# A change to a kernel

A Trainium2 kernel in Tile. Each change is traced through the code before it is run; then its result is given, and at the end why.

## The inputs

From the reference program:

~~~python
kernel_name = 'mk_adj_preln_d2_adj_256_8f8e17'
def setup_inputs(seed: int = 0):
    np.random.seed(seed)
    _w = jnp.asarray
    def _rec_inputs():
        import jax
        import jax.numpy as jnp
        _gk = jax.random.key(seed)
        x = -0.0005207 + 1.001 * jax.random.normal(jax.random.fold_in(_gk, 1), (8, 2048, 256), jnp.float32)
        _w = (1.0 + jnp.arange(2048, dtype=jnp.float32)) ** -0.5
        _w = _w / _w.mean()
        _pij = jnp.clip(0.0078125 * _w[:, None] * _w[None, :], 0.0, 1.0)
        _a = jax.random.uniform(jax.random.fold_in(_gk, 2), (2048, 2048)) < _pij
        adj = _a.astype(jnp.int32)
        return x, adj
    x, adj = _rec_inputs()
    def _L0_gnn_setup():
        import jax, jax.numpy as jnp
        import numpy as np
        import math
        CHUNK = 256
        NUM_HEADS = 4
        EPS = 1e-05
        key = jax.random.key(seed)
        ks = jax.random.split(key, 12)
        B, N, F = (4, 2048, 256)
        x = jax.random.normal(ks[0], (B, N, F), dtype=jnp.float32)
        adj_matrix = jax.random.randint(ks[1], (N, N), 0, 2, dtype=jnp.int32)
        s = 1.0 / math.sqrt(F)
        Wq = jax.random.normal(ks[2], (F, F), dtype=jnp.float32) * s
        bq = jnp.zeros((F,), dtype=jnp.float32)
        Wk = jax.random.normal(ks[3], (F, F), dtype=jnp.float32) * s
        bk = jnp.zeros((F,), dtype=jnp.float32)
        Wv = jax.random.normal(ks[4], (F, F), dtype=jnp.float32) * s
        bv = jnp.zeros((F,), dtype=jnp.float32)
        Wo = jax.random.normal(ks[5], (F, F), dtype=jnp.float32) * s
        bo = jnp.zeros((F,), dtype=jnp.float32)
        gamma = jnp.ones((F,), dtype=jnp.float32)
        beta = jnp.zeros((F,), dtype=jnp.float32)
        return {'x': x, 'adj_matrix': adj_matrix, 'Wq': Wq, 'bq': bq, 'Wk': Wk, 'bk': bk, 'Wv': Wv, 'bv': bv, 'Wo': Wo, 'bo': bo, 'gamma': gamma, 'beta': beta}
    _L0_gnn_all = _L0_gnn_setup()
    _L0_gnn_in = {k: v for k, v in _L0_gnn_all.items() if k in ('Wq', 'bq', 'Wk', 'bk', 'Wv', 'bv', 'Wo', 'bo', 'gamma', 'beta', )}
    del _L0_gnn_all
    def _L1_gnn_setup():
        import jax, jax.numpy as jnp
        import numpy as np
        IN_F = 256
        OUT_F = 256
        ALPHA = 0.01
        NEG_INF = -1000000000.0
        key = jax.random.key(seed)
        k_inp, k_adj, k_W, k_a = jax.random.split(key, 4)
        inp = jax.random.normal(k_inp, (8, 2048, IN_F), dtype=jnp.float32)
        adj = jax.random.randint(k_adj, (2048, 2048), 0, 2, dtype=jnp.int32)
        gain = 1.414
        lim_W = gain * np.sqrt(6.0 / (IN_F + OUT_F))
        W = jax.random.uniform(k_W, (IN_F, OUT_F), minval=-lim_W, maxval=lim_W, dtype=jnp.float32)
        lim_a = gain * np.sqrt(6.0 / (2 * OUT_F + 1))
        a = jax.random.uniform(k_a, (2 * OUT_F, 1), minval=-lim_a, maxval=lim_a, dtype=jnp.float32)
        return {'inp': inp, 'adj': adj, 'W': W, 'a': a}
    _L1_gnn_all = _L1_gnn_setup()
    _L1_gnn_in = {k: v for k, v in _L1_gnn_all.items() if k in ('W', 'a', )}
    del _L1_gnn_all
    return {
        "x": x,
        "adj": adj,
        "L0_gnn_Wq": _L0_gnn_in["Wq"],
        "L0_gnn_bq": _L0_gnn_in["bq"],
        "L0_gnn_Wk": _L0_gnn_in["Wk"],
        "L0_gnn_bk": _L0_gnn_in["bk"],
        "L0_gnn_Wv": _L0_gnn_in["Wv"],
        "L0_gnn_bv": _L0_gnn_in["bv"],
        "L0_gnn_Wo": _L0_gnn_in["Wo"],
        "L0_gnn_bo": _L0_gnn_in["bo"],
        "L0_gnn_gamma": _L0_gnn_in["gamma"],
        "L0_gnn_beta": _L0_gnn_in["beta"],
        "L1_gnn_W": _L1_gnn_in["W"],
        "L1_gnn_a": _L1_gnn_in["a"],
    }
~~~

## The kernel

This version passes the check below.

~~~python
from contextlib import ExitStack
import concourse.bass as bass
import concourse.tile as tile
from concourse import mybir
from concourse.masks import make_identity
from concourse._compat import with_exitstack
F32 = mybir.dt.float32
BF16 = mybir.dt.bfloat16
I32 = mybir.dt.int32
I8 = mybir.dt.int8
AF = mybir.ActivationFunctionType
ALU = mybir.AluOpType
AX = mybir.AxisListType
PSUM = bass.MemoryType.PSUM
P = 128
EPS = 1e-5
HEADS = 4
CHUNK = 256
CLIP = 10.0
SLOPE = 0.01
SHIFT = 30.0
@with_exitstack
def gnn_two_layers(
    ctx: ExitStack,
    tc: tile.TileContext,
    x: bass.AP,
    adj: bass.AP,
    wq: bass.AP,
    bq: bass.AP,
    wk: bass.AP,
    bk: bass.AP,
    wv: bass.AP,
    bv: bass.AP,
    wo: bass.AP,
    bo: bass.AP,
    gamma: bass.AP,
    beta: bass.AP,
    w1: bass.AP,
    a1: bass.AP,
    out: bass.AP,
):
    nc = tc.nc
    B, N, F = x.shape
    FC = F // P
    DH = F // HEADS
    NP = HEADS // 2
    NT = N // P
    NB = 512
    TB = NB // P
    NNB = N // NB
    NCH = N // CHUNK
    KT = CHUNK // P
    SC = float(DH) ** 0.5
    assert F == 256 and DH == 64 and N % NB == 0 and KT == 2
    const = ctx.enter_context(tc.tile_pool(name="const", bufs=1))
    xpool = ctx.enter_context(tc.tile_pool(name="xpool", bufs=2))
    small = ctx.enter_context(tc.tile_pool(name="small", bufs=4))
    ps = ctx.enter_context(tc.tile_pool(name="ps", bufs=2, space=PSUM))
    def ps_s():
        return ps.tile([P, 2, 512], F32, tag="s", name="ps_s")
    def ps_m():
        return ps.tile([P, 512], F32, tag="m", name="ps_m", bufs=4)
    nc.scalar.preload_act_table_set("natural_log_exp_and_others")
    ident = const.tile([P, P], F32, name="ident")
    make_identity(nc, ident)
    ident_b = const.tile([P, P], BF16, name="ident_b")
    nc.vector.tensor_copy(ident_b, ident)
    neghalf = const.tile([P, TB], F32, name="neghalf")
    nc.gpsimd.memset(neghalf, -0.5)
    negshift = const.tile([P, 1], F32, name="negshift")
    nc.gpsimd.memset(negshift, -SHIFT)
    ones = const.tile([P, DH], F32, name="ones")
    nc.gpsimd.memset(ones, 1.0)
    def row_bcast(pool, src, name):
        t = pool.tile([P, F], F32, name=name)
        nc.sync.dma_start(t, bass.AP(tensor=src.tensor, offset=src.offset, ap=[[0, P], [1, F]]))
        return t
    def column(src, name):
        t = const.tile([P, FC], F32, name=name)
        nc.sync.dma_start(t, src.rearrange("(c p) -> p c", p=P))
        return t
    def load_x(b, nb, tag, bufs):
        t = xpool.tile([P, TB, F], F32, tag=tag, name=tag, bufs=bufs)
        nc.sync.dma_start(t, x[b, nb * NB:(nb + 1) * NB, :].rearrange("(t p) f -> p t f", p=P))
        return t
    bq_c = column(bq, "bq_c")
    bk_c = column(bk, "bk_c")
    bv_r = row_bcast(const, bv, "bv_r")
    wqT = const.tile([P, FC, F], F32, name="wqT")
    wkT = const.tile([P, FC, F], F32, name="wkT")
    wvT = const.tile([P, FC, F], F32, name="wvT")
    woT = const.tile([P, FC, F], F32, name="woT")
    w1s = const.tile([P, FC, F + 2], F32, name="w1s")
    bounds = [const.tile([P, NT, NB], I8, name=f"bound{nb}") for nb in range(NNB)]
    lone = const.tile([P, NT], F32, name="lone")
    g = const.tile([P, NT, F + 1], F32, name="g")
    nc.gpsimd.memset(g[:, :, F:F + 1], 1.0)
    with tc.tile_pool(name="setup", bufs=2) as setup:
        for w, wT in ((wq, wqT), (wk, wkT), (wv, wvT), (wo, woT)):
            raw = setup.tile([P, FC, F], F32, tag="raw", name="raw")
            nc.sync.dma_start(raw, w.rearrange("(c p) f -> p c f", p=P))
            pt = ps_m()
            for di in range(FC):
                for do in range(FC):
                    k = di * FC + do
                    nc.tensor.transpose(pt[:, k * P:(k + 1) * P], raw[:, do, di * P:(di + 1) * P], ident)
            nc.vector.tensor_copy(wT.rearrange("p c f -> p (c f)"), pt)
        for t in range(NT):
            rows = setup.tile([P, N], I32, tag="rows", name="rows", bufs=3)
            nc.sync.dma_start(rows, adj[t * P:(t + 1) * P, :])
            z = setup.tile([P, N], BF16, tag="z", name="z")
            nc.vector.tensor_scalar(z, rows, 0.0, None, op0=ALU.is_equal)
            junk = setup.tile([P, N], BF16, tag="junk", name="junk", bufs=1)
            nc.scalar.activation(junk, z, AF.Copy, accum_out=lone[:, t:t + 1])
            dst = bounds[t // TB]
            for half in range(NT // 8):
                pt = ps.tile([P, 8, P], BF16, tag="m", name="ps_z", bufs=4)
                for k in range(8):
                    m = half * 8 + k
                    nc.tensor.transpose(pt[:, k, :], z[:, m * P:(m + 1) * P], ident_b)
                nc.vector.tensor_scalar(
                    dst[:, half * 8:(half + 1) * 8, (t % TB) * P:(t % TB + 1) * P], pt,
                    -2.0 * CLIP * SC, CLIP * SC, op0=ALU.mult, op1=ALU.add,
                )
        nc.vector.tensor_scalar(lone, lone, float(N), None, op0=ALU.is_equal)
        nc.sync.dma_start(w1s[:, :, 0:F], w1.rearrange("(c p) f -> p c f", p=P))
        for i in range(2):
            a_r = row_bcast(setup, a1[i * F:(i + 1) * F, 0], f"a{i}_r")
            for c in range(FC):
                prod = setup.tile([P, F], F32, tag="prod", name="prod")
                nc.vector.scalar_tensor_tensor(
                    prod, w1s[:, c, 0:F], 1.0, a_r, op0=ALU.mult, op1=ALU.mult,
                    accum_out=w1s[:, c, F + i:F + i + 1],
                )
    work = ctx.enter_context(tc.tile_pool(name="work", bufs=2, reuse_waits="tile"))
    bo_r = row_bcast(const, bo, "bo_r")
    gamma_r = row_bcast(const, gamma, "gamma_r")
    beta_r = row_bcast(const, beta, "beta_r")
    def norm_stats(t4, keep=False):
        stats = small.tile([P, TB, 6], F32, tag="stats", name="stats")
        mv = small.tile([P, TB, 2], F32, tag="mv", name="mv")
        for t in range(TB):
            nc.vector.bn_stats(stats[:, t, :], t4[:, t, :])
            nc.vector.bn_aggr(mv[:, t, :], stats[:, t, :])
        ve = small.tile([P, TB], F32, tag="ve", name="ve")
        nc.vector.tensor_scalar_add(ve, mv[:, :, 1], EPS)
        tag, bufs = ("krn", 2 * NNB) if keep else ("rn", 4)
        rn = small.tile([P, 2, TB], F32, tag=tag, name=tag, bufs=bufs)
        nc.gpsimd.tensor_tensor(rn[:, 0, :], ve, neghalf, op=ALU.pow)
        nc.vector.scalar_tensor_tensor(
            rn[:, 1, :], mv[:, :, 0], -1.0, rn[:, 0, :], op0=ALU.mult, op1=ALU.mult
        )
        return mv, rn
    def norm_relu(dst, src, rn, t):
        nc.scalar.activation(dst, src, AF.Relu, bias=rn[:, 1, t:t + 1], scale=rn[:, 0, t:t + 1])
    def normed_transposed(t4, rn, sums=None):
        hT = work.tile([P, FC, NB], F32, tag="hT", name="hT")
        pts = [ps_m() for _ in range(FC)]
        for t in range(TB):
            hn = work.tile([P, F], F32, tag="hn", name="hn", bufs=3)
            norm_relu(hn, t4[:, t, :], rn, t)
            for c in range(FC):
                nc.tensor.transpose(pts[c][:, t * P:(t + 1) * P], hn[:, c * P:(c + 1) * P], ident)
        if sums is None:
            nc.vector.tensor_copy(hT[:, 0, :], pts[0])
            nc.scalar.activation(hT[:, 1, :], pts[1], AF.Copy)
        else:
            for c in range(FC):
                nc.scalar.activation(hT[:, c, :], pts[c], AF.Copy, accum_out=sums[:, c:c + 1])
        return hT
    def project_qkv(hT, nb, q, k, v):
        cols = slice(nb * NB, (nb + 1) * NB)
        for w, b_c, dst in ((wqT, bq_c, q), (wkT, bk_c, k)):
            for do in range(FC):
                pp = ps_m()
                for di in range(FC):
                    nc.tensor.matmul(
                        pp, w[:, di, do * P:(do + 1) * P], hT[:, di, :], start=di == 0, stop=di == FC - 1
                    )
                nc.scalar.activation(dst[do][:, cols], pp, AF.Identity, bias=b_c[:, do:do + 1])
        for t2 in range(TB // 2):
            pp = ps_m()
            for i in range(2):
                t = 2 * t2 + i
                for di in range(FC):
                    nc.tensor.matmul(
                        pp[:, i * F:(i + 1) * F], hT[:, di, t * P:(t + 1) * P], wvT[:, di, :],
                        start=di == 0, stop=di == FC - 1,
                    )
            t0 = nb * TB + 2 * t2
            nc.vector.tensor_tensor(
                v[:, t0:t0 + 2, :], pp.rearrange("p (i f) -> p i f", i=2),
                bv_r[:, None, :].to_broadcast([P, 2, F]), op=ALU.add,
            )
    def logits(q, k, p, nb, mt):
        s = ps_s()
        for i in range(2):
            nc.tensor.matmul(
                s[:, i, :], k[p][i * DH:(i + 1) * DH, mt * P:(mt + 1) * P],
                q[p][i * DH:(i + 1) * DH, nb * NB:(nb + 1) * NB], start=True, stop=True,
            )
        e = work.tile([P, 2, NB], F32, tag="e", name="e", bufs=6)
        nc.vector.scalar_tensor_tensor(
            e, s, -CLIP * SC, bounds[nb][:, mt, :][:, None, :].to_broadcast([P, 2, NB]),
            op0=ALU.max, op1=ALU.min,
        )
        nc.scalar.activation(e, e, AF.Exp, scale=1.0 / SC)
        return e
    def mix(v, es, ctxT, p, j):
        both = work.tile([P, 2, NB], F32, tag="both", name="both")
        nc.gpsimd.tensor_tensor(both, es[0], es[1], op=ALU.add)
        num = ps_m()
        for kt in range(KT):
            for i in range(2):
                h = 2 * p + i
                nc.tensor.matmul(
                    num[i * DH:(i + 1) * DH, :], v[:, j * KT + kt, h * DH:(h + 1) * DH], es[kt][:, i, :],
                    start=kt == 0, stop=kt == KT - 1,
                )
        total = ps_m()
        for i in range(2):
            nc.tensor.matmul(total[i * DH:(i + 1) * DH, :], ones, both[:, i, :], start=True, stop=True)
        rz = work.tile([P, NB], F32, tag="rz", name="rz")
        nc.scalar.activation(rz, total, AF.Ln)
        nc.scalar.activation(rz, rz, AF.Exp, scale=-1.0)
        if j == 0:
            nc.vector.tensor_tensor(ctxT[:, p, :], num, rz, op=ALU.mult)
        else:
            nc.vector.tensor_tensor(rz, num, rz, op=ALU.mult)
            nc.gpsimd.tensor_tensor(ctxT[:, p, :], ctxT[:, p, :], rz, op=ALU.add)
    def finish_layer0(x4, rn0, ctxT):
        o4 = work.tile([P, TB, F], F32, tag="o4", name="o4", bufs=1)
        for t2 in range(TB // 2):
            pp = ps_m()
            for i in range(2):
                t = 2 * t2 + i
                for c in range(FC):
                    nc.tensor.matmul(
                        pp[:, i * F:(i + 1) * F], ctxT[:, c, t * P:(t + 1) * P], woT[:, c, :],
                        start=c == 0, stop=c == FC - 1,
                    )
            nc.vector.tensor_tensor(
                o4[:, 2 * t2:2 * t2 + 2, :], pp.rearrange("p (i f) -> p i f", i=2),
                bo_r[:, None, :].to_broadcast([P, 2, F]), op=ALU.add,
            )
        for t in range(TB):
            hn = work.tile([P, F], F32, tag="hn", name="hn", bufs=3)
            norm_relu(hn, x4[:, t, :], rn0, t)
            nc.gpsimd.tensor_tensor(o4[:, t, :], o4[:, t, :], hn, op=ALU.add)
        mv, rn = norm_stats(o4)
        for t in range(TB):
            o = o4[:, t, :]
            nc.vector.scalar_tensor_tensor(o, o, mv[:, t, 0:1], gamma_r, op0=ALU.subtract, op1=ALU.mult)
            nc.vector.scalar_tensor_tensor(o, o, rn[:, 0, t:t + 1], beta_r, op0=ALU.mult, op1=ALU.add)
        nc.gpsimd.tensor_tensor(x4, x4, o4, op=ALU.add)
    def start_layer1(x4, nb, sd, sums):
        _, rn = norm_stats(x4)
        hT = normed_transposed(x4, rn, sums[:, nb, :])
        for i in range(TB):
            t = nb * TB + i
            pp = ps_m()[:, 0:F + 2]
            for di in range(FC):
                nc.tensor.matmul(
                    pp, hT[:, di, i * P:(i + 1) * P], w1s[:, di, :], start=di == 0, stop=di == FC - 1
                )
            nc.scalar.activation(g[:, t, 0:F], pp[:, 0:F], AF.Copy)
            nc.vector.tensor_copy(sd[:, :, t], pp[:, F:F + 2])
    def layer1(b, xs, sd, sums):
        hsum = small.tile([P, FC], F32, tag="hsum", name="hsum")
        nc.vector.tensor_reduce(hsum, sums.rearrange("p n c -> p c n"), AX.X, ALU.add)
        pm = ps_m()[:, 0:F]
        for c in range(FC):
            nc.tensor.matmul(
                pm, hsum[:, c:c + 1].to_broadcast([P, P]), w1s[:, c, 0:F], start=c == 0, stop=c == FC - 1
            )
        mean = work.tile([P, F], F32, tag="mean", name="mean", bufs=1)
        nc.scalar.activation(mean, pm, AF.Relu, scale=1.0 / N)
        cd = small.tile([P, 2, NT], F32, tag="cd", name="cd", bufs=2)
        nc.scalar.activation(cd[:, 0, :], sd[:, 1, :], AF.Exp)
        nc.scalar.activation(cd[:, 1, :], sd[:, 1, :], AF.Exp, scale=SLOPE, bias=negshift)
        src = work.tile([P, N], F32, tag="src", name="src", bufs=1)
        for c4 in range(NNB):
            pt = ps_m()
            for i in range(TB):
                t = TB * c4 + i
                nc.tensor.transpose(
                    pt[:, i * P:(i + 1) * P], sd[:, 0, t:t + 1].to_broadcast([P, P]), ident
                )
            nc.scalar.activation(
                src[:, c4 * NB:(c4 + 1) * NB], pt, AF.Exp, scale=1.0 - SLOPE, bias=negshift
            )
        for nb in range(NNB):
            if nb % 2 == 0:
                accs = [a[:, i, :] for a in (ps_s(), ps_s()) for i in range(2)]
            else:
                accs = [ps_m() for _ in range(TB)]
            for j2 in range(NT // 2):
                w = work.tile([P, 2, NB], F32, tag="e", name="w", bufs=6)
                for i in range(2):
                    j = 2 * j2 + i
                    nc.vector.tensor_scalar(
                        w[:, i, :], src[:, nb * NB:(nb + 1) * NB], cd[:, 0, j:j + 1], cd[:, 1, j:j + 1],
                        op0=ALU.mult, op1=ALU.max,
                    )
                nc.vector.scalar_tensor_tensor(
                    w, bounds[nb][:, 2 * j2:2 * j2 + 2, :], 0.0, w, op0=ALU.is_gt, op1=ALU.mult
                )
                for i in range(2):
                    j = 2 * j2 + i
                    for t in range(TB):
                        nc.tensor.matmul(
                            accs[t][:, 0:F + 1], w[:, i, t * P:(t + 1) * P], g[:, j, :],
                            start=j == 0, stop=j == NT - 1,
                        )
            x4 = xs[nb]
            for t in range(TB):
                acc = accs[t]
                rz = small.tile([P, 1], F32, tag="rz1", name="rz1")
                nc.vector.tensor_scalar(rz, acc[:, F:F + 1], 1e-37, None, op0=ALU.max)
                nc.vector.reciprocal(rz, rz)
                r = work.tile([P, F], F32, tag="r", name="r", bufs=2)
                nc.scalar.activation(r, acc[:, 0:F], AF.Relu, scale=rz)
                nc.vector.scalar_tensor_tensor(
                    r, mean, lone[:, nb * TB + t:nb * TB + t + 1], r, op0=ALU.mult, op1=ALU.add
                )
                nc.gpsimd.tensor_tensor(x4[:, t, :], x4[:, t, :], r, op=ALU.add)
            nc.sync.dma_start(out[b, nb * NB:(nb + 1) * NB, :].rearrange("(t p) f -> p t f", p=P), x4)
    def project(b):
        q = [work.tile([P, N], F32, tag=f"q{i}", name=f"q{i}", bufs=1) for i in range(NP)]
        k = [work.tile([P, N], F32, tag=f"k{i}", name=f"k{i}", bufs=1) for i in range(NP)]
        v = work.tile([P, NT, F], F32, tag="v", name="v", bufs=1)
        rns = []
        for nb in range(NNB):
            x4 = load_x(b, nb, "xp", 2)
            _, rn = norm_stats(x4, keep=True)
            project_qkv(normed_transposed(x4, rn), nb, q, k, v)
            rns.append(rn)
        return q, k, v, rns
    qkv = project(0)
    for b in range(B):
        q, k, v, rns = qkv
        sd = small.tile([P, 2, NT], F32, tag="sd", name="sd", bufs=2)
        sums = small.tile([P, NNB, FC], F32, tag="sums", name="sums", bufs=2)
        xs = []
        for nb in range(NNB):
            ctxT = work.tile([P, NP, NB], F32, tag="ctx", name="ctxT")
            ahead = None
            for p in range(NP):
                for j in range(NCH):
                    es = [logits(q, k, p, nb, j * KT + kt) for kt in range(KT)]
                    if ahead is not None:
                        mix(v, ahead[2], ctxT, *ahead[:2])
                    ahead = (p, j, es)
            mix(v, ahead[2], ctxT, *ahead[:2])
            xs.append(load_x(b, nb, "x", NNB))
            finish_layer0(xs[nb], rns[nb], ctxT)
            start_layer1(xs[nb], nb, sd, sums)
        if b + 1 < B:
            qkv = project(b + 1)
        layer1(b, xs, sd, sums)
_INS = [
    "x", "adj", "L0_gnn_Wq", "L0_gnn_bq", "L0_gnn_Wk", "L0_gnn_bk", "L0_gnn_Wv", "L0_gnn_bv",
    "L0_gnn_Wo", "L0_gnn_bo", "L0_gnn_gamma", "L0_gnn_beta", "L1_gnn_W", "L1_gnn_a",
]
def kernel(**inputs):
    import numpy as _np
    import concourse.bacc as _bacc
    import concourse.tile as _tile
    from concourse import mybir as _mybir
    from concourse.bass_utils import run_bass_kernel_spmd as _run
    nc = _bacc.Bacc("TRN2", target_bir_lowering=False, num_devices=1)
    arrays, args = {}, []
    for name in _INS:
        a = _np.ascontiguousarray(inputs[name])
        arrays[f"in_{name}_dram"] = a
        args.append(nc.dram_tensor(f"in_{name}_dram", a.shape, _mybir.dt.from_np(a.dtype), kind="ExternalInput").ap())
    shape = tuple(arrays["in_x_dram"].shape)
    args.append(nc.dram_tensor("out_0_dram", shape, F32, kind="ExternalOutput").ap())
    with _tile.TileContext(nc) as tc:
        gnn_two_layers(tc, *args)
    r = _run(nc, [arrays], core_ids=[0])
    return r.results[0]["out_0_dram"]
~~~

## The check

Each version is built for the chip and then run in the instruction-level simulator with its race detector on. The run must end, and the outputs must be finite and agree with the reference within bounds. A version can fail by a data race, a semaphore race, a deadlock, NaN or inf, wrong values, a read of memory that it has not written, or a refusal by the build. The simulator fills memory that was never written with NaN and refuses most reads of bytes that still belong to an earlier tile. Tile gives a tile its slot at its first write; tiles of one tag take their slots in the order in which the code first writes them, while other ready work may be reordered; a deadlock over slots is found when the kernel is built.

## Change 1, to the kernel above

~~~diff
--- before.py
+++ after.py
@@ -136,102 +136,167 @@
     bo_r = row_bcast(const, bo, "bo_r")
     gamma_r = row_bcast(const, gamma, "gamma_r")
     beta_r = row_bcast(const, beta, "beta_r")
-    def norm_stats(t4, keep=False):
-        stats = small.tile([P, TB, 6], F32, tag="stats", name="stats")
-        mv = small.tile([P, TB, 2], F32, tag="mv", name="mv")
-        for t in range(TB):
-            nc.vector.bn_stats(stats[:, t, :], t4[:, t, :])
-            nc.vector.bn_aggr(mv[:, t, :], stats[:, t, :])
+    def norm_stats(t4, mv, tiles):
+        for t in tiles:
+            stats = small.tile([P, 6], F32, tag="stats", name="stats")
+            nc.vector.bn_stats(stats, t4[:, t, :])
+            nc.vector.bn_aggr(mv[:, t, :], stats)
+    def norm_power(mv, rn):
         ve = small.tile([P, TB], F32, tag="ve", name="ve")
         nc.vector.tensor_scalar_add(ve, mv[:, :, 1], EPS)
-        tag, bufs = ("krn", 2 * NNB) if keep else ("rn", 4)
-        rn = small.tile([P, 2, TB], F32, tag=tag, name=tag, bufs=bufs)
         nc.gpsimd.tensor_tensor(rn[:, 0, :], ve, neghalf, op=ALU.pow)
+    def norm_shift(mv, rn):
         nc.vector.scalar_tensor_tensor(
             rn[:, 1, :], mv[:, :, 0], -1.0, rn[:, 0, :], op0=ALU.mult, op1=ALU.mult
         )
+    def norm_tiles(tag, bufs):
+        mv = small.tile([P, TB, 2], F32, tag="mv", name="mv")
+        rn = small.tile([P, 2, TB], F32, tag=tag, name=tag, bufs=bufs)
         return mv, rn
-    def norm_relu(dst, src, rn, t):
-        nc.scalar.activation(dst, src, AF.Relu, bias=rn[:, 1, t:t + 1], scale=rn[:, 0, t:t + 1])
-    def normed_transposed(t4, rn, sums=None):
-        hT = work.tile([P, FC, NB], F32, tag="hT", name="hT")
-        pts = [ps_m() for _ in range(FC)]
+    def normed(t4, rn, t2):
+        hn = work.tile([P, 2, F], F32, tag="hn", name="hn", bufs=3)
+        for i in range(2):
+            t = 2 * t2 + i
+            nc.scalar.activation(
+                hn[:, i, :], t4[:, t, :], AF.Relu, bias=rn[:, 1, t:t + 1], scale=rn[:, 0, t:t + 1]
+            )
+        return hn
+    def transposed(hns, c):
+        pt = ps_m()
         for t in range(TB):
-            hn = work.tile([P, F], F32, tag="hn", name="hn", bufs=3)
-            norm_relu(hn, t4[:, t, :], rn, t)
+            nc.tensor.transpose(pt[:, t * P:(t + 1) * P], hns[t // 2][:, t % 2, c * P:(c + 1) * P], ident)
+        return pt
+    class Projection:
+        def __init__(self, b):
+            self.b = b
+            self.q = self.k = self.v = None
+            self.x, self.mv, self.rn, self.hns, self.hT = {}, {}, {}, {}, {}
+        def load(self, nb):
+            self.x[nb] = load_x(self.b, nb, "xp", 2)
+            self.mv[nb], self.rn[nb] = norm_tiles("krn", 2 * NNB)
+        def stats(self, nb, tiles):
+            norm_stats(self.x[nb], self.mv[nb], tiles)
+            if tiles[-1] == TB - 1:
+                norm_power(self.mv[nb], self.rn[nb])
+        def shift(self, nb):
+            norm_shift(self.mv[nb], self.rn[nb])
+        def norm(self, nb, t2):
+            self.hns.setdefault(nb, []).append(normed(self.x[nb], self.rn[nb], t2))
+        def turn(self, nb, c):
+            if c == 0:
+                self.hT[nb] = work.tile([P, FC, NB], F32, tag="hT", name="hT")
+            pt = transposed(self.hns[nb], c)
+            if c == 0:
+                nc.vector.tensor_copy(self.hT[nb][:, 0, :], pt)
+            else:
+                nc.scalar.activation(self.hT[nb][:, 1, :], pt, AF.Copy)
+        def tiles(self):
+            self.q = [work.tile([P, N], F32, tag=f"q{i}", name=f"q{i}", bufs=1) for i in range(NP)]
+            self.k = [work.tile([P, N], F32, tag=f"k{i}", name=f"k{i}", bufs=1) for i in range(NP)]
+        def qk(self, nb):
+            cols = slice(nb * NB, (nb + 1) * NB)
+            for w, b_c, dst in ((wqT, bq_c, self.q), (wkT, bk_c, self.k)):
+                for do in range(FC):
+                    pp = ps_m()
+                    for di in range(FC):
+                        nc.tensor.matmul(
+                            pp, w[:, di, do * P:(do + 1) * P], self.hT[nb][:, di, :],
+                            start=di == 0, stop=di == FC - 1,
+                        )
+                    nc.scalar.activation(dst[do][:, cols], pp, AF.Identity, bias=b_c[:, do:do + 1])
+        def values(self, nb):
+            if self.v is None:
+                self.v = work.tile([P, NT, F], F32, tag="v", name="v", bufs=1)
+            for t2 in range(TB // 2):
+                pp = ps_m()
+                for i in range(2):
+                    t = 2 * t2 + i
+                    for di in range(FC):
+                        nc.tensor.matmul(
+                            pp[:, i * F:(i + 1) * F], self.hT[nb][:, di, t * P:(t + 1) * P], wvT[:, di, :],
+                            start=di == 0, stop=di == FC - 1,
+                        )
+                t0 = nb * TB + 2 * t2
+                nc.vector.tensor_tensor(
+                    self.v[:, t0:t0 + 2, :], pp.rearrange("p (i f) -> p i f", i=2),
+                    bv_r[:, None, :].to_broadcast([P, 2, F]), op=ALU.add,
+                )
+        def ready(self, nb):
+            self.load(nb)
+            self.stats(nb, range(TB))
+            self.shift(nb)
+            for t2 in range(TB // 2):
+                self.norm(nb, t2)
             for c in range(FC):
-                nc.tensor.transpose(pts[c][:, t * P:(t + 1) * P], hn[:, c * P:(c + 1) * P], ident)
-        if sums is None:
-            nc.vector.tensor_copy(hT[:, 0, :], pts[0])
-            nc.scalar.activation(hT[:, 1, :], pts[1], AF.Copy)
-        else:
-            for c in range(FC):
-                nc.scalar.activation(hT[:, c, :], pts[c], AF.Copy, accum_out=sums[:, c:c + 1])
-        return hT
-    def project_qkv(hT, nb, q, k, v):
-        cols = slice(nb * NB, (nb + 1) * NB)
-        for w, b_c, dst in ((wqT, bq_c, q), (wkT, bk_c, k)):
-            for do in range(FC):
-                pp = ps_m()
-                for di in range(FC):
+                self.turn(nb, c)
+    class Attention:
+        STEPS = [(nb, p, j) for nb in range(NNB) for p in range(NP) for j in range(NCH)]
+        def __init__(self, proj):
+            self.q, self.k, self.v = proj.q, proj.k, proj.v
+            self.es, self.both, self.num, self.rz, self.ctxT = {}, {}, {}, {}, {}
+        def front(self, n):
+            nb, p, j = self.STEPS[n]
+            ss = []
+            for kt in range(KT):
+                mt = j * KT + kt
+                s = ps_s()
+                for i in range(2):
                     nc.tensor.matmul(
-                        pp, w[:, di, do * P:(do + 1) * P], hT[:, di, :], start=di == 0, stop=di == FC - 1
+                        s[:, i, :], self.k[p][i * DH:(i + 1) * DH, mt * P:(mt + 1) * P],
+                        self.q[p][i * DH:(i + 1) * DH, nb * NB:(nb + 1) * NB], start=True, stop=True,
                     )
-                nc.scalar.activation(dst[do][:, cols], pp, AF.Identity, bias=b_c[:, do:do + 1])
-        for t2 in range(TB // 2):
-            pp = ps_m()
+                ss.append(s)
+            es = self.es[n] = []
+            for kt in range(KT):
+                mt = j * KT + kt
+                e = work.tile([P, 2, NB], F32, tag="e", name="e", bufs=6)
+                nc.vector.scalar_tensor_tensor(
+                    e, ss[kt], -CLIP * SC, bounds[nb][:, mt, :][:, None, :].to_broadcast([P, 2, NB]),
+                    op0=ALU.max, op1=ALU.min,
+                )
+                nc.scalar.activation(e, e, AF.Exp, scale=1.0 / SC)
+                es.append(e)
+            both = self.both[n] = work.tile([P, 2, NB], F32, tag="both", name="both")
+            nc.gpsimd.tensor_tensor(both, es[0], es[1], op=ALU.add)
+        def back(self, n):
+            nb, p, j = self.STEPS[n]
+            es, both = self.es.pop(n), self.both.pop(n)
+            num = self.num[n] = ps_m()
+            for kt in range(KT):
+                for i in range(2):
+                    h = 2 * p + i
+                    nc.tensor.matmul(
+                        num[i * DH:(i + 1) * DH, :], self.v[:, j * KT + kt, h * DH:(h + 1) * DH],
+                        es[kt][:, i, :], start=kt == 0, stop=kt == KT - 1,
+                    )
+            total = ps_m()
             for i in range(2):
-                t = 2 * t2 + i
-                for di in range(FC):
-                    nc.tensor.matmul(
-                        pp[:, i * F:(i + 1) * F], hT[:, di, t * P:(t + 1) * P], wvT[:, di, :],
-                        start=di == 0, stop=di == FC - 1,
-                    )
-            t0 = nb * TB + 2 * t2
-            nc.vector.tensor_tensor(
-                v[:, t0:t0 + 2, :], pp.rearrange("p (i f) -> p i f", i=2),
-                bv_r[:, None, :].to_broadcast([P, 2, F]), op=ALU.add,
-            )
-    def logits(q, k, p, nb, mt):
-        s = ps_s()
-        for i in range(2):
-            nc.tensor.matmul(
-                s[:, i, :], k[p][i * DH:(i + 1) * DH, mt * P:(mt + 1) * P],
-                q[p][i * DH:(i + 1) * DH, nb * NB:(nb + 1) * NB], start=True, stop=True,
-            )
-        e = work.tile([P, 2, NB], F32, tag="e", name="e", bufs=6)
-        nc.vector.scalar_tensor_tensor(
-            e, s, -CLIP * SC, bounds[nb][:, mt, :][:, None, :].to_broadcast([P, 2, NB]),
-            op0=ALU.max, op1=ALU.min,
-        )
-        nc.scalar.activation(e, e, AF.Exp, scale=1.0 / SC)
-        return e
-    def mix(v, es, ctxT, p, j):
-        both = work.tile([P, 2, NB], F32, tag="both", name="both")
-        nc.gpsimd.tensor_tensor(both, es[0], es[1], op=ALU.add)
-        num = ps_m()
-        for kt in range(KT):
-            for i in range(2):
-                h = 2 * p + i
-                nc.tensor.matmul(
-                    num[i * DH:(i + 1) * DH, :], v[:, j * KT + kt, h * DH:(h + 1) * DH], es[kt][:, i, :],
-                    start=kt == 0, stop=kt == KT - 1,
-                )
-        total = ps_m()
-        for i in range(2):
-            nc.tensor.matmul(total[i * DH:(i + 1) * DH, :], ones, both[:, i, :], start=True, stop=True)
-        rz = work.tile([P, NB], F32, tag="rz", name="rz")
-        nc.scalar.activation(rz, total, AF.Ln)
-        nc.scalar.activation(rz, rz, AF.Exp, scale=-1.0)
-        if j == 0:
-            nc.vector.tensor_tensor(ctxT[:, p, :], num, rz, op=ALU.mult)
-        else:
-            nc.vector.tensor_tensor(rz, num, rz, op=ALU.mult)
-            nc.gpsimd.tensor_tensor(ctxT[:, p, :], ctxT[:, p, :], rz, op=ALU.add)
-    def finish_layer0(x4, rn0, ctxT):
-        o4 = work.tile([P, TB, F], F32, tag="o4", name="o4", bufs=1)
-        for t2 in range(TB // 2):
-            pp = ps_m()
+                nc.tensor.matmul(total[i * DH:(i + 1) * DH, :], ones, both[:, i, :], start=True, stop=True)
+            rz = self.rz[n] = work.tile([P, NB], F32, tag="rz", name="rz", bufs=3)
+            nc.scalar.activation(rz, total, AF.Ln)
+            nc.scalar.activation(rz, rz, AF.Exp, scale=-1.0)
+        def close(self, n):
+            nb, p, j = self.STEPS[n]
+            num, rz = self.num.pop(n), self.rz.pop(n)
+            if (p, j) == (0, 0):
+                self.ctxT[nb] = work.tile([P, NP, NB], F32, tag="ctx", name="ctxT")
+            dst = self.ctxT[nb][:, p, :]
+            if j == 0:
+                nc.vector.tensor_tensor(dst, num, rz, op=ALU.mult)
+            else:
+                nc.vector.tensor_tensor(rz, num, rz, op=ALU.mult)
+                nc.gpsimd.tensor_tensor(dst, dst, rz, op=ALU.add)
+    class Between:
+        def __init__(self, nb, proj, attention, sd, sums):
+            self.nb, self.proj, self.attention, self.sd, self.sums = nb, proj, attention, sd, sums
+            self.hn0, self.pp, self.hns = {}, {}, []
+        def load(self):
+            self.x4 = load_x(self.proj.b, self.nb, "x", NNB)
+        def residual(self, t2):
+            self.hn0[t2] = normed(self.x4, self.proj.rn[self.nb], t2)
+        def output(self, t2):
+            ctxT = self.attention.ctxT[self.nb]
+            pp = self.pp[t2] = ps_m()
             for i in range(2):
                 t = 2 * t2 + i
                 for c in range(FC):
@@ -239,125 +304,275 @@
                         pp[:, i * F:(i + 1) * F], ctxT[:, c, t * P:(t + 1) * P], woT[:, c, :],
                         start=c == 0, stop=c == FC - 1,
                     )
+        def take(self, t2):
+            if t2 == 0:
+                self.o4 = work.tile([P, TB, F], F32, tag="o4", name="o4", bufs=1)
+                self.mv, self.rn = norm_tiles("rn", 4)
             nc.vector.tensor_tensor(
-                o4[:, 2 * t2:2 * t2 + 2, :], pp.rearrange("p (i f) -> p i f", i=2),
-                bo_r[:, None, :].to_broadcast([P, 2, F]), op=ALU.add,
+                self.o4[:, 2 * t2:2 * t2 + 2, :], self.pp[t2].rearrange("p (i f) -> p i f", i=2),
+                self.hn0[t2], op=ALU.add,
             )
-        for t in range(TB):
-            hn = work.tile([P, F], F32, tag="hn", name="hn", bufs=3)
-            norm_relu(hn, x4[:, t, :], rn0, t)
-            nc.gpsimd.tensor_tensor(o4[:, t, :], o4[:, t, :], hn, op=ALU.add)
-        mv, rn = norm_stats(o4)
-        for t in range(TB):
-            o = o4[:, t, :]
-            nc.vector.scalar_tensor_tensor(o, o, mv[:, t, 0:1], gamma_r, op0=ALU.subtract, op1=ALU.mult)
-            nc.vector.scalar_tensor_tensor(o, o, rn[:, 0, t:t + 1], beta_r, op0=ALU.mult, op1=ALU.add)
-        nc.gpsimd.tensor_tensor(x4, x4, o4, op=ALU.add)
-    def start_layer1(x4, nb, sd, sums):
-        _, rn = norm_stats(x4)
-        hT = normed_transposed(x4, rn, sums[:, nb, :])
-        for i in range(TB):
-            t = nb * TB + i
-            pp = ps_m()[:, 0:F + 2]
+        def bias(self):
+            nc.vector.tensor_tensor(
+                self.o4, self.o4, bo_r[:, None, :].to_broadcast([P, TB, F]), op=ALU.add
+            )
+        def stats(self, tiles):
+            norm_stats(self.o4, self.mv, tiles)
+            if tiles[-1] == TB - 1:
+                norm_power(self.mv, self.rn)
+        def scaled(self, t):
+            o = self.o4[:, t, :]
+            nc.vector.scalar_tensor_tensor(o, o, self.mv[:, t, 0:1], gamma_r, op0=ALU.subtract, op1=ALU.mult)
+            nc.vector.scalar_tensor_tensor(o, o, self.rn[:, 0, t:t + 1], beta_r, op0=ALU.mult, op1=ALU.add)
+        def add(self, t2):
+            two = slice(2 * t2, 2 * t2 + 2)
+            nc.gpsimd.tensor_tensor(self.x4[:, two, :], self.x4[:, two, :], self.o4[:, two, :], op=ALU.add)
+        def stats1(self, tiles):
+            if tiles[0] == 0:
+                self.mv1, self.rn1 = norm_tiles("rn", 4)
+            norm_stats(self.x4, self.mv1, tiles)
+            if tiles[-1] == TB - 1:
+                norm_power(self.mv1, self.rn1)
+        def shift1(self):
+            norm_shift(self.mv1, self.rn1)
+        def norm1(self, t2):
+            self.hns.append(normed(self.x4, self.rn1, t2))
+        def turn1(self, c):
+            self.pt = transposed(self.hns, c)
+        def keep1(self, c):
+            if c == 0:
+                self.hT = work.tile([P, FC, NB], F32, tag="hT", name="hT")
+            nc.scalar.activation(
+                self.hT[:, c, :], self.pt, AF.Copy, accum_out=self.sums[:, self.nb, c:c + 1]
+            )
+        def values(self, t):
+            pp = self.pp[t] = ps_m()
             for di in range(FC):
                 nc.tensor.matmul(
-                    pp, hT[:, di, i * P:(i + 1) * P], w1s[:, di, :], start=di == 0, stop=di == FC - 1
-                )
-            nc.scalar.activation(g[:, t, 0:F], pp[:, 0:F], AF.Copy)
-            nc.vector.tensor_copy(sd[:, :, t], pp[:, F:F + 2])
-    def layer1(b, xs, sd, sums):
-        hsum = small.tile([P, FC], F32, tag="hsum", name="hsum")
-        nc.vector.tensor_reduce(hsum, sums.rearrange("p n c -> p c n"), AX.X, ALU.add)
-        pm = ps_m()[:, 0:F]
-        for c in range(FC):
-            nc.tensor.matmul(
-                pm, hsum[:, c:c + 1].to_broadcast([P, P]), w1s[:, c, 0:F], start=c == 0, stop=c == FC - 1
-            )
-        mean = work.tile([P, F], F32, tag="mean", name="mean", bufs=1)
-        nc.scalar.activation(mean, pm, AF.Relu, scale=1.0 / N)
-        cd = small.tile([P, 2, NT], F32, tag="cd", name="cd", bufs=2)
-        nc.scalar.activation(cd[:, 0, :], sd[:, 1, :], AF.Exp)
-        nc.scalar.activation(cd[:, 1, :], sd[:, 1, :], AF.Exp, scale=SLOPE, bias=negshift)
-        src = work.tile([P, N], F32, tag="src", name="src", bufs=1)
-        for c4 in range(NNB):
+                    pp[:, 0:F + 2], self.hT[:, di, t * P:(t + 1) * P], w1s[:, di, :],
+                    start=di == 0, stop=di == FC - 1,
+                )
+        def keep(self, t):
+            pp = self.pp[t]
+            at = self.nb * TB + t
+            nc.scalar.activation(g[:, at, 0:F], pp[:, 0:F], AF.Copy)
+            nc.vector.tensor_copy(self.sd[:, :, at], pp[:, F:F + 2])
+        def beside(self):
+            return {
+                0: [self.load],
+                2: [lambda: self.residual(0), lambda: self.output(0)],
+                3: [lambda: self.take(0), lambda: self.residual(1), lambda: self.output(1)],
+                4: [lambda: self.take(1)],
+                5: [self.bias],
+                6: [lambda: self.stats(range(0, 2))],
+                7: [lambda: self.stats(range(2, 4))],
+                8: [lambda: self.scaled(0)],
+                9: [lambda: self.scaled(1), lambda: self.add(0)],
+                10: [lambda: self.scaled(2)],
+                11: [lambda: self.scaled(3), lambda: self.add(1)],
+                12: [lambda: self.stats1(range(0, 2))],
+                13: [lambda: self.stats1(range(2, 4))],
+                14: [self.shift1, lambda: self.norm1(0)],
+                15: [lambda: self.norm1(1)],
+                16: [lambda: self.turn1(0)],
+                17: [lambda: self.keep1(0), lambda: self.turn1(1)],
+                18: [lambda: self.keep1(1)],
+                19: [lambda: self.values(0)],
+                20: [lambda: self.keep(0), lambda: self.values(1)],
+                21: [lambda: self.keep(1), lambda: self.values(2)],
+                22: [lambda: self.keep(2), lambda: self.values(3)],
+                23: [lambda: self.keep(3)],
+            }
+    class Layer1:
+        def __init__(self, b, xs, sd, sums):
+            self.b, self.xs, self.sd, self.sums = b, xs, sd, sums
+            self.src = {}
+        def mean(self):
+            hsum = small.tile([P, FC], F32, tag="hsum", name="hsum")
+            nc.vector.tensor_reduce(hsum, self.sums.rearrange("p n c -> p c n"), AX.X, ALU.add)
+            pm = ps_m()[:, 0:F]
+            for c in range(FC):
+                nc.tensor.matmul(
+                    pm, hsum[:, c:c + 1].to_broadcast([P, P]), w1s[:, c, 0:F], start=c == 0, stop=c == FC - 1
+                )
+            self.average = work.tile([P, F], F32, tag="mean", name="mean", bufs=1)
+            nc.scalar.activation(self.average, pm, AF.Relu, scale=1.0 / N)
+        def targets(self):
+            self.cd = small.tile([P, 2, NT], F32, tag="cd", name="cd", bufs=2)
+            nc.scalar.activation(self.cd[:, 0, :], self.sd[:, 1, :], AF.Exp)
+            nc.scalar.activation(self.cd[:, 1, :], self.sd[:, 1, :], AF.Exp, scale=SLOPE, bias=negshift)
+        def sources(self, nb):
             pt = ps_m()
             for i in range(TB):
-                t = TB * c4 + i
+                t = TB * nb + i
                 nc.tensor.transpose(
-                    pt[:, i * P:(i + 1) * P], sd[:, 0, t:t + 1].to_broadcast([P, P]), ident
-                )
-            nc.scalar.activation(
-                src[:, c4 * NB:(c4 + 1) * NB], pt, AF.Exp, scale=1.0 - SLOPE, bias=negshift
+                    pt[:, i * P:(i + 1) * P], self.sd[:, 0, t:t + 1].to_broadcast([P, P]), ident
+                )
+            self.src[nb] = work.tile([P, NB], F32, tag="src", name="src")
+            nc.scalar.activation(self.src[nb], pt, AF.Exp, scale=1.0 - SLOPE, bias=negshift)
+        def weights(self, nb, j2):
+            w = work.tile([P, 2, NB], F32, tag="e", name="w", bufs=6)
+            for i in range(2):
+                j = 2 * j2 + i
+                nc.vector.tensor_scalar(
+                    w[:, i, :], self.src[nb], self.cd[:, 0, j:j + 1], self.cd[:, 1, j:j + 1],
+                    op0=ALU.mult, op1=ALU.max,
+                )
+            nc.vector.scalar_tensor_tensor(
+                w, bounds[nb][:, 2 * j2:2 * j2 + 2, :], 0.0, w, op0=ALU.is_gt, op1=ALU.mult
             )
-        for nb in range(NNB):
+            return w
+        def accumulators(self, nb):
             if nb % 2 == 0:
-                accs = [a[:, i, :] for a in (ps_s(), ps_s()) for i in range(2)]
-            else:
-                accs = [ps_m() for _ in range(TB)]
-            for j2 in range(NT // 2):
-                w = work.tile([P, 2, NB], F32, tag="e", name="w", bufs=6)
-                for i in range(2):
-                    j = 2 * j2 + i
-                    nc.vector.tensor_scalar(
-                        w[:, i, :], src[:, nb * NB:(nb + 1) * NB], cd[:, 0, j:j + 1], cd[:, 1, j:j + 1],
-                        op0=ALU.mult, op1=ALU.max,
+                return [a[:, i, :] for a in (ps_s(), ps_s()) for i in range(2)]
+            return [ps_m() for _ in range(TB)]
+        def products(self, accs, w, j2):
+            for i in range(2):
+                j = 2 * j2 + i
+                for t in range(TB):
+                    nc.tensor.matmul(
+                        accs[t][:, 0:F + 1], w[:, i, t * P:(t + 1) * P], g[:, j, :],
+                        start=j == 0, stop=j == NT - 1,
                     )
-                nc.vector.scalar_tensor_tensor(
-                    w, bounds[nb][:, 2 * j2:2 * j2 + 2, :], 0.0, w, op0=ALU.is_gt, op1=ALU.mult
-                )
-                for i in range(2):
-                    j = 2 * j2 + i
-                    for t in range(TB):
-                        nc.tensor.matmul(
-                            accs[t][:, 0:F + 1], w[:, i, t * P:(t + 1) * P], g[:, j, :],
-                            start=j == 0, stop=j == NT - 1,
-                        )
-            x4 = xs[nb]
+        def finish(self, nb, accs):
+            x4 = self.xs[nb]
             for t in range(TB):
                 acc = accs[t]
                 rz = small.tile([P, 1], F32, tag="rz1", name="rz1")
                 nc.vector.tensor_scalar(rz, acc[:, F:F + 1], 1e-37, None, op0=ALU.max)
                 nc.vector.reciprocal(rz, rz)
-                r = work.tile([P, F], F32, tag="r", name="r", bufs=2)
+                r = work.tile([P, F], F32, tag="r", name="r")
                 nc.scalar.activation(r, acc[:, 0:F], AF.Relu, scale=rz)
                 nc.vector.scalar_tensor_tensor(
-                    r, mean, lone[:, nb * TB + t:nb * TB + t + 1], r, op0=ALU.mult, op1=ALU.add
+                    r, self.average, lone[:, nb * TB + t:nb * TB + t + 1], r, op0=ALU.mult, op1=ALU.add
                 )
                 nc.gpsimd.tensor_tensor(x4[:, t, :], x4[:, t, :], r, op=ALU.add)
-            nc.sync.dma_start(out[b, nb * NB:(nb + 1) * NB, :].rearrange("(t p) f -> p t f", p=P), x4)
-    def project(b):
-        q = [work.tile([P, N], F32, tag=f"q{i}", name=f"q{i}", bufs=1) for i in range(NP)]
-        k = [work.tile([P, N], F32, tag=f"k{i}", name=f"k{i}", bufs=1) for i in range(NP)]
-        v = work.tile([P, NT, F], F32, tag="v", name="v", bufs=1)
-        rns = []
-        for nb in range(NNB):
-            x4 = load_x(b, nb, "xp", 2)
-            _, rn = norm_stats(x4, keep=True)
-            project_qkv(normed_transposed(x4, rn), nb, q, k, v)
-            rns.append(rn)
-        return q, k, v, rns
-    qkv = project(0)
+            nc.sync.dma_start(out[self.b, nb * NB:(nb + 1) * NB, :].rearrange("(t p) f -> p t f", p=P), x4)
+    E = mybir.EngineType
+    ctx.enter_context(tc.manual_schedule(engines={E.PE, E.DVE, E.Activation, E.Pool}))
+    STEPS = len(Attention.STEPS)
+    PER = STEPS // NNB
+    proj = Projection(0)
+    proj.tiles()
+    for nb in range(NNB):
+        proj.ready(nb)
+        proj.qk(nb)
+        proj.values(nb)
+    att = Attention(proj)
+    att.front(0)
     for b in range(B):
-        q, k, v, rns = qkv
         sd = small.tile([P, 2, NT], F32, tag="sd", name="sd", bufs=2)
         sums = small.tile([P, NNB, FC], F32, tag="sums", name="sums", bufs=2)
-        xs = []
-        for nb in range(NNB):
-            ctxT = work.tile([P, NP, NB], F32, tag="ctx", name="ctxT")
-            ahead = None
-            for p in range(NP):
-                for j in range(NCH):
-                    es = [logits(q, k, p, nb, j * KT + kt) for kt in range(KT)]
-                    if ahead is not None:
-                        mix(v, ahead[2], ctxT, *ahead[:2])
-                    ahead = (p, j, es)
-            mix(v, ahead[2], ctxT, *ahead[:2])
-            xs.append(load_x(b, nb, "x", NNB))
-            finish_layer0(xs[nb], rns[nb], ctxT)
-            start_layer1(xs[nb], nb, sd, sums)
-        if b + 1 < B:
-            qkv = project(b + 1)
-        layer1(b, xs, sd, sums)
+        blocks = [Between(nb, proj, att, sd, sums) for nb in range(NNB)]
+        todo = {}
+        for nb in range(NNB - 1):
+            for at, work_ in blocks[nb].beside().items():
+                todo.setdefault((nb + 1) * PER + at, []).extend(work_)
+        last = blocks[NNB - 1]
+        todo.setdefault(STEPS - 4, []).append(last.load)
+        ahead = Projection(b + 1) if b + 1 < B else None
+        if ahead:
+            todo.setdefault(STEPS - 10, []).append(lambda: ahead.load(0))
+            todo.setdefault(STEPS - 8, []).append(lambda: ahead.stats(0, range(0, 2)))
+            todo.setdefault(STEPS - 7, []).append(lambda: ahead.stats(0, range(2, 4)))
+            todo.setdefault(STEPS - 6, []).extend([lambda: ahead.shift(0), lambda: ahead.norm(0, 0)])
+            todo.setdefault(STEPS - 5, []).extend([lambda: ahead.norm(0, 1), lambda: ahead.load(1)])
+            todo.setdefault(STEPS - 4, []).append(lambda: ahead.turn(0, 0))
+            todo.setdefault(STEPS - 3, []).append(lambda: ahead.turn(0, 1))
+            todo.setdefault(STEPS - 2, []).append(lambda: ahead.stats(1, range(0, 2)))
+            todo.setdefault(STEPS - 1, []).append(lambda: ahead.stats(1, range(2, 4)))
+        for n in range(1, STEPS + 1):
+            if n < STEPS:
+                att.front(n)
+            att.back(n - 1)
+            if n >= 2:
+                att.close(n - 2)
+            for do in todo.get(n, ()):
+                do()
+        last.residual(0)
+        last.residual(1)
+        att.close(STEPS - 1)
+        if ahead:
+            ahead.tiles()
+            ahead.qk(0)
+            ahead.shift(1)
+            ahead.norm(1, 0)
+            ahead.norm(1, 1)
+        last.output(0)
+        last.output(1)
+        last.take(0)
+        last.take(1)
+        last.bias()
+        last.stats(range(TB))
+        if ahead:
+            ahead.values(0)
+            ahead.turn(1, 0)
+            ahead.turn(1, 1)
+        for t in range(TB):
+            last.scaled(t)
+            if t % 2:
+                last.add(t // 2)
+        if ahead:
+            ahead.load(2)
+            ahead.qk(1)
+            ahead.stats(2, range(TB))
+            ahead.values(1)
+        last.stats1(range(TB))
+        last.shift1()
+        if ahead:
+            ahead.shift(2)
+            ahead.norm(2, 0)
+            ahead.norm(2, 1)
+            ahead.turn(2, 0)
+            ahead.turn(2, 1)
+            ahead.load(3)
+            ahead.stats(3, range(TB))
+            ahead.qk(2)
+        last.norm1(0)
+        last.norm1(1)
+        if ahead:
+            ahead.values(2)
+        last.turn1(0)
+        last.keep1(0)
+        last.turn1(1)
+        last.keep1(1)
+        if ahead:
+            ahead.shift(3)
+            ahead.norm(3, 0)
+            ahead.norm(3, 1)
+            ahead.turn(3, 0)
+            ahead.turn(3, 1)
+        for t in range(TB):
+            last.values(t)
+            last.keep(t)
+        one = Layer1(b, [blk.x4 for blk in blocks], sd, sums)
+        if ahead:
+            ahead.qk(3)
+        one.targets()
+        one.sources(0)
+        one.sources(1)
+        if ahead:
+            ahead.values(3)
+        one.mean()
+        pieces = [(nb, j2) for nb in range(NNB) for j2 in range(NT // 2)]
+        ws, accs, done = {}, {}, None
+        for i in range(2):
+            ws[i] = one.weights(*pieces[i])
+        for i, (nb, j2) in enumerate(pieces):
+            if i + 2 < len(pieces):
+                ws[i + 2] = one.weights(*pieces[i + 2])
+            if j2 == 0:
+                accs[nb] = one.accumulators(nb)
+            if j2 == 2 and nb + 1 < NNB and nb + 1 not in one.src:
+                one.sources(nb + 1)
+            one.products(accs[nb], ws.pop(i), j2)
+            if j2 == 1 and nb > 0:
+                one.finish(nb - 1, accs.pop(nb - 1))
+            if ahead and i == len(pieces) - 3:
+                proj = ahead
+                att = Attention(proj)
+                att.front(0)
+        one.finish(NNB - 1, accs.pop(NNB - 1))
 _INS = [
     "x", "adj", "L0_gnn_Wq", "L0_gnn_bq", "L0_gnn_Wk", "L0_gnn_bk", "L0_gnn_Wv", "L0_gnn_bv",
     "L0_gnn_Wo", "L0_gnn_bo", "L0_gnn_gamma", "L0_gnn_beta", "L1_gnn_W", "L1_gnn_a",
~~~

### Trace

1. The diff, hunk by hunk.
   - Norm helpers are split; `stats` is per tile, and `hn` becomes `[P, 2, F]` with 3 slots.
   - `Projection` takes over q, k, v, `xp` and `hT`.
   - `Attention` splits a step into `front`, `back` and `close`: tags `s` (2 slots of two banks), `m` (4 slots of one bank), `e` (6), `both` (2), `rz` (3).
   - `Between` replaces layer 0's finish and layer 1's start; `beside()` has keys 0 to 23.
   - `Layer1` gets `src` per block (2 slots), filled by `sources` through `ps_m()`.
   - The driver adds `tc.manual_schedule` on PE, DVE, Activation and Pool, a `todo` table and a hand-written interleave.

2. Space. In bytes per partition, with small tiles rounded to 32:
   - const: 1088 + 64 + 1024 + 8192 + 2080 + 32768 + 64 + 16448 + 3072 = 64800.
   - xpool: 2 × 4096 + 4 × 4096 = 24576.
   - work: hT 8, hn 6, e 24, both 8, rz 6, ctx 8, o4 4, mean 1, src 4, q 16, k 16, v 16 and r 2 KiB, which is 119 KiB = 121856.
   - small: about 1600.

   The sum is 212832, against about 208 KiB = 212992 usable (the Trainium skill's page on SBUF). It fits narrowly. `setup` closes before `work` opens. PSUM is 2 × 2 + 4 = 8 banks, which is all of them.

3. Attention steps. Does `front(n)` find slots? The two `s` tiles of step n-1 are read by DVE inside `front(n-1)`. `e` holds two tiles for n-1 and two for n, four of six. `both` of n-2 was consumed by `back(n-2)`. These close.

4. Tag `m` in the steady loop. At trip n, `num(n-2)`, `num(n-1)` and `total` are live, three of four, and a pending `pp` or `pt` makes four. At trips 19/3 and 20/4, where two blocks overlap, `values(0)` and `output(1)` are both pending beside `num(n-2)` and `num(n-1)`, so `total` is a fifth. Is that a cycle? `num(n-2)` is freed by DVE's `nc.vector.tensor_tensor(rz, num, rz, op=ALU.mult)` in `close(n-2)`. Its inputs `num` and `rz` come from the previous trip, and the DVE work before it in `front(n)` needs only the earlier matmuls of `front(n)`. So PE waits and DVE proceeds: a delay, not a cycle.

5. Tag `hn` after the loop. `residual(0)` and `residual(1)` take two slots and `ahead.norm(1, 0)` the third; `ahead.norm(1, 1)` must wait for `last.take(0)` on DVE. That take needs PE's `output(0)`, which needs ctxT from `close(63)`, and `qk(0)`'s evacuations, which precede the norms on ACT. No part of that chain needs the waiting activation. It closes.

6. The `todo` table with numbers. N = 2048, CHUNK = 256, so NCH = 8, NP = 2, NNB = 4, STEPS = 64, PER = 16. Keys are `(nb + 1) * PER + at`.
   - Block 0: 16 to 39.
   - Block 1: 32 to 55.
   - Block 2: 48 to 71.

   The driver runs `for n in range(1, STEPS + 1)`, so the last trip is n = 64 and keys 65 to 71 are never called. For block 2, `turn1(0)` runs at 64, but `keep1(0)`, `turn1(1)`, `keep1(1)`, every `values` and every `keep` do not.

7. Does anything else write block 2's results? `g[:, 8..11, 0:F]`, `sd[:, :, 8..11]` and `sums[:, 2, :]` are written only by `keep` and `keep1`. After the loop only `last`, which is block 3, is finished by hand. `one.targets()` reads all of `sd[:, 1, :]`, and `one.mean()` reads all of `sums`. In batch 0 those bytes were never written, so a run that got this far would read unwritten memory or NaN.

8. Layer 1's slots. For even blocks `accumulators` returns four halves of two `s` tiles; for odd blocks it is `return [ps_m() for _ in range(TB)]`, which is four `m` tiles, all of tag `m`. Block 0 runs in `s`. `sources(0)` and `sources(1)` ran before the loop, so at (0, 2) the test `nb + 1 not in one.src` skips.

9. Block 1 by hand.
   - At (1, 0), `products` first writes all four `m` accumulators with `start=j == 0`.
   - At (1, 1), they accumulate j = 2 and 3, and `finish(0)` runs on `s` tiles, freeing no `m`.
   - At (1, 2), nb + 1 = 2 is not in `one.src`, so `one.sources(2)` is called before `one.products(accs[1], ..., 2)`. Its `pt = ps_m()` is a fifth tile of a four-slot tag, first written by `nc.tensor.transpose`.

   Can a slot be free? The accumulators are read only by `finish(1)`, called at (2, 1), after matmuls j = 4 to 15 of block 1.

10. Could the transpose be moved behind those matmuls? PE is among the engines of `tc.manual_schedule(engines={E.PE, ...})`, whose purpose in this code is to keep the written order. The transposes of `sources(2)` stand before the matmuls of (1, 2) on PE. PE therefore waits for a bank whose release needs matmuls queued behind the waiting transpose. Other engines cannot help: `finish(1)` on DVE and ACT needs the j = 15 products. In addition, `weights(2, 0)` needs `src[2]`. The circle is closed and does not depend on timing.

11. Remaining places. The operands suit their engines: Pool touches only SBUF (`both`, `dst`, `rz`, `x4`, `o4` among others), and each DVE op has at most one PSUM tensor input (`take` has `pp` in PSUM and `hn0` in SBUF). In written order layer 1 needs at most three w tiles plus two from `front(0)` at once, five of the six `e` slots.

12. Weighing. Two faults are certain: block 2's dropped work (unwritten reads when run) and the fifth `m` tile at (1, 2). The second is a cycle over slots, which the build finds before anything is executed, so it should be met first. The forecast is a deadlock at build, with an unwritten read or NaN the alternative if the builder let the order slip.

Verdict before the run: it deadlocks (chance of passing: 2 in 100).

### Result

The version deadlocked.

~~~text
DeadlockException: Deadlock detected!
Tile xp_5970 (needed by I-5971, InstDMACopy from kernel.py::84) is waiting for a slot of tag 'xp' (without tag= or offset=, a tile's tag is its name) of pool 'xpool' (bufs=2); all of that tag's slots are held by xp_5503, xp_5684.
Tile ps_m_3435 (needed by I-3436, InstMatmult from kernel.py::408) is waiting for a slot of tag 'm' of pool 'ps' (bufs=4); all of that tag's slots are held by ps_m_3378, ps_m_3379, ps_m_3380, ps_m_3381.
Tile x_4748 (needed by I-4749, InstDMACopy from kernel.py::84) is waiting for a slot of tag 'x' (without tag= or offset=, a tile's tag is its name) of pool 'xpool' (bufs=4); all of that tag's slots are held by x_1803, x_2340, x_2778, x_4239.
If the tiles on a line above must be live at the same time, raise bufs= for their tag or give some of them another tag.
  line 594, in kernel: with _tile.TileContext(nc) as tc:
~~~

## Trying a fix

Steps 9 and 10: ps_m_3435, first written by I-3436 on line 408 in `sources(2)`, needs tag m (bufs=4), held by block 1's accumulators ps_m_3378 to ps_m_3381. Its transpose must precede them. Steps 6 and 7's dropped block 2 work, hidden behind this, also needs running.

~~~diff
--- before.py
+++ after.py
@@ -490,7 +490,10 @@
             for do in todo.get(n, ()):
                 do()
+        att.close(STEPS - 1)
+        for n in range(STEPS + 1, max(todo) + 1):
+            for do in todo.get(n, ()):
+                do()
         last.residual(0)
         last.residual(1)
-        att.close(STEPS - 1)
         if ahead:
             ahead.tiles()
@@ -564,4 +567,6 @@
             if j2 == 0:
                 accs[nb] = one.accumulators(nb)
+            if nb % 2 == 0 and j2 == NT // 2 - 1 and nb + 2 < NNB:
+                one.sources(nb + 2)
             if j2 == 2 and nb + 1 < NNB and nb + 1 not in one.src:
                 one.sources(nb + 1)
~~~

At (0, 7) no accumulator holds `m`, and `weights(0, 7)` is already issued, so `src[0]`'s slot frees for `src[2]`. `sources(3)` follows `finish(1)`. Keys 65 to 71 now run before `residual(0)`, so `turn1(1)` releases block 2's `hn` slots first, and closing step 63 earlier frees `num`. No tile is added. The remaining risk is an order cycle elsewhere or a fault that the build had hidden; passing is likely. Chance of passing: 85 in 100.

The patched version passed the check.

The pass confirms that taking `sources(2)` before block 1's accumulators cures the fault for the check; the patched version was not run on a chip. "Its transpose must precede them" is too strong: `finish(0)` frees `s` slots at (1, 1), which could serve. "No tile is added" is false: keys 65 to 71 create five `ps_m` tiles and an `hT`. The leftover loop and the earlier `att.close(STEPS - 1)` were not run apart from the moved `sources(2)`.

## Why change 1 failed

A wait for a slot closes into a cycle when all of the tag's slots are held and every holder's release needs work that must come after the waiter, by data or, as here, by the order kept on one engine. Here it follows from a slot being given at a tile's first write, together with PE's kept order. Before the change, `layer1` filled all of `src`, every `pt` included, before it took any accumulator, so no transpose stood between an accumulator's first and last product.

On a chip. The build stops while the instructions are being ordered, so no program exists and nothing reaches a chip.

The trace in hindsight. The forecast of a deadlock at build was right, and steps 9 and 10 decided it.

Step 4 is false in part: "At trips 19/3 and 20/4" makes `total` a fifth tile at both. At 19/3, `values(0)` and `output(1)` come after `back`; `total` is the fourth, beside two `num` tiles and `output(0)`. It is the fifth only at 20/4.

Step 10's reading of `tc.manual_schedule` was a guess, and the message bears it out.

Step 6's second fault, keys 65 to 71 never called, is real in the code, but no run showed it: the build stopped first, and the patched version calls those keys.

To carry over. When a helper that takes a tile from a PSUM tag is moved into an accumulation loop under a hand-written order, count the slots that the open accumulators of that tag hold at that trip. If none is left, check whether their release needs work that is queued behind the helper's first write on its engine, or that depends on the helper's result.
